# A change to a kernel

A Trainium2 kernel in Tile for eight cores. Each change is traced through the code before it is run; then its result is given, and at the end why.

## The reference

~~~python
import numpy as np
import jax
import jax.numpy as jnp
def _softmax(x, axis=-1):
    return jax.nn.softmax(x, axis=axis)
def _gelu(x):
    return jax.nn.gelu(x, approximate=True)
def _silu(x):
    return jax.nn.silu(x)
def _sigmoid(x):
    return jax.nn.sigmoid(x)
def _layernorm(x, axis=-1, eps=1e-05):
    m = jnp.mean(x, axis=axis, keepdims=True)
    v = jnp.var(x, axis=axis, keepdims=True)
    return (x - m) / jnp.sqrt(v + eps)
def _scatter_add(tgt, idx, src, axis=0):
    return tgt.at[idx].add(src)
def _segment_sum(src, seg, n):
    return jax.ops.segment_sum(src, seg, n)
kernel_name = 'mk_rec_standalone_d1_rec_r8_3a3ae0'
def setup_float32(seed: int=0):
    np.random.seed(seed)
    _w = jnp.asarray
    def _rec_inputs():
        import jax
        import jax.numpy as jnp
        _rk = jax.random.key(0)
        r_x0 = -9.80646e-05 + 1.00041 * jax.random.normal(jax.random.fold_in(_rk, 1), (2048, 128), jnp.float32)
        r_x = 0.00222621 + 0.99962 * jax.random.normal(jax.random.fold_in(_rk, 2), (2048, 128), jnp.float32)
        return (r_x0, r_x)
    r_x0, r_x = _rec_inputs()
    def _L0_rec_setup():
        import jax, jax.numpy as jnp
        import numpy as np
        B, FIELD, H_PREV, H_NEXT = (512, 128, 128, 256)
        key = jax.random.key(0)
        k0, k1, k2, k3 = jax.random.split(key, 4)
        x0 = jax.random.normal(k0, (B, FIELD), dtype=jnp.float32)
        x = jax.random.normal(k1, (B, H_PREV), dtype=jnp.float32)
        fan_in = H_PREV * FIELD
        bound = 1.0 / np.sqrt(fan_in)
        W = jax.random.uniform(k2, (H_NEXT, FIELD, H_PREV), dtype=jnp.float32, minval=-bound, maxval=bound)
        b = jax.random.uniform(k3, (H_NEXT,), dtype=jnp.float32, minval=-bound, maxval=bound)
        return {'x0': x0, 'x': x, 'W': W, 'b': b}
    _L0_rec_all = _L0_rec_setup()
    _L0_rec_in = {k: v for k, v in _L0_rec_all.items() if k in ('W', 'b')}
    del _L0_rec_all
    return {'r_x0': r_x0, 'r_x': r_x, 'L0_rec_W': _L0_rec_in['W'], 'L0_rec_b': _L0_rec_in['b']}
def reference_float32(r_x0, r_x, L0_rec_W, L0_rec_b):
    import jax
    import jax.numpy as jnp
    def _L0_rec_ref(x0, x, W, b):
        import jax, jax.numpy as jnp
        import numpy as np
        B, FIELD, H_PREV, H_NEXT = (512, 128, 128, 256)
        outer = x0[:, :, None] * x[:, None, :]
        out = jnp.einsum('bfp,ofp->bo', outer, W) + b
        return out[:, :, None]
    y = _L0_rec_ref(r_x0, r_x, L0_rec_W, L0_rec_b)
    return y
_drawn_inputs = setup_float32
def setup_float32(seed=0):
    import zlib
    import numpy as np
    out = dict(_drawn_inputs(seed))
    spreads = {}
    factors = {'L0_rec_b': 7.738}
    for name, (base, spread) in spreads.items():
        noise = np.random.default_rng([zlib.crc32(name.encode()), seed]).standard_normal(out[name].shape)
        drawn = base * np.exp(spread * noise) if base else spread * noise
        out[name] = jnp.asarray(drawn.astype(out[name].dtype))
    for name, factor in factors.items():
        out[name] = (out[name] * factor).astype(out[name].dtype)
    return out
def setup_inputs():
    return {k: jnp.asarray(v).astype(jnp.bfloat16) for k, v in setup_float32(0).items()}
def reference(**inputs):
    out = reference_float32(**{k: v.astype(jnp.float32) for k, v in inputs.items()})
    return jax.tree.map(lambda v: v.astype(jnp.bfloat16), out)
~~~

## The kernel

This version passes the check below.

~~~python
from concourse import mybir
from concourse.libnrt import (
    PhysicalAddress,
    get_dma_mask_from_physical,
    logical_to_physical_core_id,
)
B, F, P, O = 2048, 128, 128, 256
N = 8
BL = B // N
T = BL // 128
DIRECT = 7
EARLY = DIRECT - 5
NATURAL = 4
ROWS = [(7, 32), (39, 89)]
SPREADS = [(f, 4) for f in range(7, 39, 4)] + [
    (f, min(8, F - f)) for f in range(39, F, 8)
]
BIAS_AT, REBASE_AT, ADD_FROM = 63, 95, 71
LOADS = [4, 10, 8, 8, 9, 9, 9, 9, 9, 10, 10, 10, 9, 7, 3]
ACCS = [(0, 0, 256), (1, 0, 192), (1, 192, 64)]
SENDS = [(0, 0, 128), (0, 128, 128), (1, 0, 192), (1, 192, 64)]
BF = mybir.dt.bfloat16
F32 = mybir.dt.float32
E = mybir.EngineType
MUL = mybir.AluOpType.mult
ADD = mybir.AluOpType.add
def input_shard_spec():
    rows = (("core_a", "core_b", "hbm"), None)
    return {"r_x0": rows, "r_x": rows}
def steps():
    weights, t = [0.0] * (NATURAL - 1) + [4950.0], 2041.0
    for c, n in enumerate(LOADS):
        t += 41.0 * (c == 5)
        weights += [t + 224.0 * n + 938.0] * n
        t += max(1190.0, 224.0 * n + 280.0) - (0.0 if c else 64.0)
    bcast = max(4091.0, 2041.0 + 224.0 * LOADS[0] + 112.0 + 940.0)
    outer, vector = [1e9] * F, 4490.0
    for f, n in SPREADS:
        bcast += 375.0 + 125.0 * n
        busy = bcast + {BIAS_AT: 531.0, REBASE_AT: 1000.0}.get(f, 0.0)
        vector = max(vector, bcast + 60.0) + 60.0 + 134.5 * n
        outer[f : f + n] = [vector + 168.0] * n
        bcast = busy
    free = 5750.0
    order = [("natural", 0), ("x", 0), ("natural", 1), ("natural", 2)]
    now, done, direct = 3730.0, [DIRECT] * len(ACCS), 0
    def spend(cols, times=1):
        t = now
        for _ in range(times):
            rate = 1.2 if t < 4984.0 else 2.4 if t < 8398.0 else 1.95
            t += cols / rate + (2.5 if rate == 2.4 else 0.0)
        return t
    while min(done) < F:
        if direct < DIRECT and weights[direct] <= now:
            order.append(("direct", direct))
            now = spend(O, 2)
            direct += 1
            if direct == 1:
                order.append(("natural", NATURAL - 1))
                now = spend(128, 2)
            continue
        for a, (_, _, cols) in enumerate(ACCS):
            f = done[a]
            if f < F and max(weights[f], outer[f], free * (a == 2)) <= now:
                last = a == 0 and f == F - LOADS[-1]
                order += [(a, k) for k in range(f, F if last else f + 1)]
                now = spend(cols, F - f if last else 1)
                done[a] = order[-1][1] + 1
                break
        else:
            now += 10.0
    return order
def kernel(tc, ins, outs):
    nc = tc.nc
    x0_d, x_d, w_d, b_d = (
        ins["r_x0"],
        ins["r_x"],
        ins["L0_rec_W"],
        ins["L0_rec_b"],
    )
    out_d = outs[0]
    w_rows = w_d.rearrange("o f p -> o (f p)")
    with (
        tc.sbuf_pool(name="const", bufs=1) as const,
        tc.sbuf_pool(name="wide", bufs=1) as wide,
        tc.sbuf_pool(name="bcp", bufs=3) as bcp,
        tc.sbuf_pool(name="outp", bufs=8) as outp,
        tc.psum_pool(name="acc", bufs=1) as accp,
        tc.psum_pool(name="pb", bufs=6) as pbp,
        tc.manual_schedule(engines={E.PE, E.DVE, E.Activation, E.Pool, E.SP}),
    ):
        ident = const.tile([128, 128], BF, name="ident")
        zero = const.tile([128, 256], BF, name="zero")
        count = const.tile([128, 2, 32], BF, name="count")
        xs = const.tile([128, T, P], BF, name="xs")
        x0s = const.tile([128, T, DIRECT], BF, name="x0s")
        xT = const.tile([P, BL], BF, name="xT")
        x4 = const.tile([P, BL, 4], BF, name="x4")
        x0row = const.tile([128, BL, 90], BF, name="x0row")
        bias = const.tile([128, O], BF, name="bias")
        idle = const.tile([128, 2], BF, name="idle")
        base = const.tile([128, T, O], F32, name="base")
        factor = const.tile([128, T, DIRECT], F32, name="factor")
        w_rows_of = const.tile([128, 2, NATURAL, P], BF, name="w_rows_of")
        natural = const.tile([P, NATURAL, O], BF, name="natural")
        wt, w_of, first_of = [], [natural[:, f, :] for f in range(NATURAL)], []
        for c, n in enumerate(LOADS):
            first_of.append(len(w_of))
            wt.append(wide.tile([P, n, O], BF, name=f"w{c}"))
            w_of += [wt[c][:, i, :] for i in range(n)]
        y = [const.tile([128, O], BF, name=f"y{t}") for t in range(T)]
        every = [const.tile([128, N, O], BF, name=f"every{t}") for t in range(T)]
        acc = [
            accp.tile([128, cols], F32, name=f"acc{a}")
            for a, (_, _, cols) in enumerate(ACCS[:2])
        ]
        def load(c):
            f, n = first_of[c], LOADS[c]
            nc.sync.dma_start_transpose(
                out=wt[c][:], in_=w_rows[:, f * P : (f + n) * P]
            )
        def load_row(k, engine):
            f, n = ROWS[k]
            engine.dma_start(
                out=x0row[k * 32 : k * 32 + 1, :, 0:n],
                in_=x0_d[:, f : f + n].rearrange("(q t) f -> t q f", t=T),
            )
        nc.sync.dma_start(
            out=w_rows_of[:],
            in_=w_d[:, 0:NATURAL, :].rearrange("(h o) f p -> o h f p", h=2),
        )
        for c in range(5):
            load(c)
        nc.scalar.dma_start(out=xs[:], in_=x_d.rearrange("(q t) p -> q t p", t=T))
        load_row(0, nc.scalar)
        nc.vector.memset(zero[:], 0.0)
        nc.scalar.copy(idle[:], zero[:, 0:2])
        nc.vector.memset(count[:, 1, :], 1.0)
        nc.vector.tensor_tensor_scan(
            count[:, 0, :], zero[:, 0:32], count[:, 1, :], 0.0, ADD, ADD
        )
        nc.vector.transpose(count[:, 1, :], count[:, 0, :])
        nc.vector.memset(ident[:], 0.0)
        for q in range(0, 128, 32):
            nc.vector.tensor_tensor(
                ident[q : q + 32, q : q + 32],
                count[q : q + 32, 0, :],
                count[q : q + 32, 1, :],
                mybir.AluOpType.is_equal,
            )
        spare = pbp.tile([128, 512], F32, name="pb")
        for _ in range(11):
            nc.tensor.matmul(
                spare[:, 0:256], zero[:, 0:128], zero[:], start=True, stop=True
            )
        w_tr = [pbp.tile([128, O], BF, name="pb") for _ in range(NATURAL)]
        direct, scaled, biased, outer = [], [], [], [None] * F
        def spread(h):
            n = dict(SPREADS)[h]
            k = max(k for k, (f, _) in enumerate(ROWS) if f <= h)
            m = h - ROWS[k][0]
            row = x0row[32 * k : 32 * k + 1, :, m : m + n]
            few = min(n, 4)
            halves = -(-n // 4)
            bc = bcp.tile([128, halves, BL, 4], BF, name=f"bc{halves}")
            nc.gpsimd.partition_broadcast(
                bc[:, :, :, 0:few], row.rearrange("p b (g k) -> p g b k", k=few)
            )
            if h == BIAS_AT:
                nc.gpsimd.dma_start(out=bias[:], in_=b_d[:].partition_broadcast(128))
            if h == REBASE_AT:
                nc.gpsimd.remote_dma_hostgen_rebase()
            tile = outp.tile([P, halves, BL, 4], BF, name=f"outer{halves}")
            nc.vector.tensor_tensor(
                tile[:, :, :, 0:few],
                bc[:, :, :, 0:few],
                x4[:, :, 0:few].unsqueeze(1).to_broadcast([P, halves, BL, few]),
                MUL,
            )
            outer[h : h + n] = [tile[:, k // 4, :, k % 4] for k in range(n)]
            if h < ADD_FROM:
                return
            if scaled:
                first = scaled.pop()[:] if len(scaled) == DIRECT else base[:]
                nc.vector.tensor_tensor(base[:], first, scaled.pop()[:], ADD)
            elif not biased:
                biased.append(True)
                nc.vector.tensor_tensor(
                    base[:],
                    base[:],
                    bias[:].unsqueeze(1).to_broadcast([128, T, O]),
                    ADD,
                )
        def load_rest():
            nc.vector.memset(x0row[32:33, 0, 0:1], 0.0)
            load_row(1, nc.scalar)
            nc.scalar.copy(wt[5][0:1, 0, 0:2], zero[0:1, 0:2])
            for c in range(5, len(LOADS)):
                load(c)
        def expand():
            for rows, copy in (
                (slice(0, 168), nc.vector.tensor_copy),
                (slice(168, 256), nc.scalar.copy),
            ):
                copy(
                    x4[:, rows, :],
                    xT[:, rows].unsqueeze(2).to_broadcast([P, rows.stop - rows.start, 4]),
                )
        for a, f in steps():
            if a == "natural":
                for h in range(2):
                    nc.tensor.transpose(
                        w_tr[f][:, h * 128 : (h + 1) * 128],
                        w_rows_of[:, h, f, :],
                        ident[:],
                    )
                (nc.scalar.copy if f == 1 else nc.vector.tensor_copy)(w_of[f], w_tr[f][:])
                if f == 0:
                    nc.vector.memset(x0s[0:1, 0, 0:1], 0.0)
                if f == 1:
                    nc.scalar.dma_start(
                        out=x0s[:], in_=x0_d[:, 0:DIRECT].rearrange("(q t) f -> q t f", t=T)
                    )
                if f == 2:
                    expand()
                continue
            if a == "x":
                for t in range(T):
                    tr = pbp.tile([128, 128], BF, name="pb")
                    nc.tensor.transpose(tr[:], xs[:, t, :], ident[:])
                    nc.vector.tensor_copy(xT[:, t * 128 : (t + 1) * 128], tr[:])
                continue
            if a == "direct":
                pb = pbp.tile([128, T, O], F32, name="pb")
                for t in range(T):
                    nc.tensor.matmul(
                        pb[:, t, :],
                        xT[:, t * 128 : (t + 1) * 128],
                        w_of[f],
                        start=True,
                        stop=True,
                    )
                direct.append(pb)
                scaled.append(wide.tile([128, T, O], F32, name=f"scaled{f}"))
                if f < EARLY:
                    nc.scalar.copy(scaled[f][:], pb[:])
                    direct[f] = scaled[f]
                if f == EARLY - 1:
                    load_rest()
                if f + 1 < DIRECT:
                    continue
                nc.scalar.copy(factor[:], x0s[:])
                for k, pb in enumerate(direct):
                    for t in range(T):
                        nc.scalar.mul(
                            scaled[k][:, t, :], pb[:, t, :], factor[:, t, k : k + 1]
                        )
                continue
            if outer[f] is None:
                spread(f)
            t, o, cols = ACCS[a]
            if a == len(acc):
                acc.append(pbp.tile([128, cols], F32, name="pb"))
            parts, into = [(o, cols)], acc[a][:]
            if a == 0 and f >= F - LOADS[-1]:
                if f > F - LOADS[-1]:
                    continue
                parts = [p[1:] for p in SENDS if p[0] == 0]
            for first, n in parts:
                fields = range(f, F if len(parts) > 1 else f + 1)
                if first > o:
                    nc.vector.tensor_tensor(
                        base[:, t, first : first + n],
                        acc[a][:, first : first + n],
                        base[:, t, first : first + n],
                        ADD,
                    )
                    into = pbp.tile([128, n], F32, name="pb")[:]
                for k in fields:
                    if outer[k] is None:
                        spread(k)
                    nc.tensor.matmul(
                        into[:, 0:n],
                        outer[k][:, t * 128 : (t + 1) * 128],
                        w_of[k][:, first : first + n],
                        start=k == DIRECT or (first > o and k == f),
                        stop=k == F - 1,
                    )
                if fields[-1] == F - 1:
                    nc.vector.tensor_tensor(
                        y[t][:, first : first + n],
                        into[:, 0:n],
                        base[:, t, first : first + n],
                        ADD,
                    )
        rows = out_d.rearrange("(r q t) o u -> t q r (o u)", r=N, t=T)
        with tc.collective(
            replica_groups=[list(range(N))],
            shared_outs=[e[:] for e in every],
            sems=2 * T,
        ) as cc:
            for arm in tc.SwitchCoreId([E.Pool, E.SP, E.Activation]):
                me = arm.logical % N
                first = arm.logical - me
                phys = [
                    logical_to_physical_core_id(first + r, arm.node_id_4)
                    for r in range(N)
                ]
                masks = [get_dma_mask_from_physical(p, phys[0]) for p in phys]
                root = PhysicalAddress.from_phys(phys[0], node_id=arm.node_id_4)
                far = [m != masks[0] for m in masks]
                if me:
                    for t, o, cols in SENDS:
                        cc.remote_dma(
                            every[t][:, me, o : o + cols],
                            y[t][:, o : o + cols],
                            remote_sem=cc.sems[2 * t + far[me]],
                            pid=root.pnc,
                            routing_id=root.rid,
                            dma_engine_mask=masks[me],
                        )
                    continue
                cc.wait_entry_barrier(synchronizes=[e[:] for e in every])
                for t in range(T):
                    nc.gpsimd.dma_start(
                        out=rows[t, :, 0, :], in_=y[t][:]
                    )
                    sends = sum(a[0] == t for a in SENDS)
                    for side in (False, True):
                        ranks = [r for r in range(1, N) if far[r] == side]
                        if not ranks:
                            continue
                        cc.wait_inc(
                            cc.sems[2 * t + side],
                            sends * sum(bin(masks[r]).count("1") for r in ranks),
                            acquire=[every[t][:, r, :] for r in ranks],
                        )
                        starts = [r for r in ranks if r - 1 not in ranks]
                        for r in starts:
                            end = r
                            while end in ranks:
                                end += 1
                            nc.sync.dma_start(
                                out=rows[t, :, r:end, :], in_=every[t][:, r:end, :]
                            )
~~~

## The check

Each version is built for the chip and then run in the instruction-level simulator with its race detector on. The run must end, and the outputs must be finite and agree with the reference within bounds. A version can fail by a data race, a semaphore race, a deadlock, NaN or inf, wrong values, a read of memory that it has not written, or a refusal by the build. The simulator fills memory that was never written with NaN and refuses most reads of bytes that still belong to an earlier tile. Tile gives a tile its slot at its first write; tiles of one tag take their slots in the order in which the code first writes them, while other ready work may be reordered; a deadlock over slots is found when the kernel is built.

## Change 1, to the kernel above

~~~diff
--- before.py
+++ after.py
@@ -8,14 +8,14 @@
 N = 8
 BL = B // N
 T = BL // 128
-DIRECT = 7
+DIRECT = 8
 EARLY = DIRECT - 5
 NATURAL = 4
-ROWS = [(7, 32), (39, 89)]
-SPREADS = [(f, 4) for f in range(7, 39, 4)] + [
-    (f, min(8, F - f)) for f in range(39, F, 8)
+ROWS = [(8, 32), (40, 88)]
+SPREADS = [(f, 4) for f in range(8, 40, 4)] + [
+    (f, min(8, F - f)) for f in range(40, F, 8)
 ]
-BIAS_AT, REBASE_AT, ADD_FROM = 63, 95, 71
+BIAS_AT, REBASE_AT, ADD_FROM = 64, 96, 72
 LOADS = [4, 10, 8, 8, 9, 9, 9, 9, 9, 10, 10, 10, 9, 7, 3]
 ACCS = [(0, 0, 256), (1, 0, 192), (1, 192, 64)]
 SENDS = [(0, 0, 128), (0, 128, 128), (1, 0, 192), (1, 192, 64)]
@@ -41,7 +41,7 @@
         vector = max(vector, bcast + 60.0) + 60.0 + 134.5 * n
         outer[f : f + n] = [vector + 168.0] * n
         bcast = busy
-    free = 5750.0
+    free = 6200.0
     order = [("natural", 0), ("x", 0), ("natural", 1), ("natural", 2)]
     now, done, direct = 3730.0, [DIRECT] * len(ACCS), 0
     def spend(cols, times=1):
@@ -96,7 +96,7 @@
         x0s = const.tile([128, T, DIRECT], BF, name="x0s")
         xT = const.tile([P, BL], BF, name="xT")
         x4 = const.tile([P, BL, 4], BF, name="x4")
-        x0row = const.tile([128, BL, 90], BF, name="x0row")
+        x0row = const.tile([128, BL, 88], BF, name="x0row")
         bias = const.tile([128, O], BF, name="bias")
         idle = const.tile([128, 2], BF, name="idle")
         base = const.tile([128, T, O], F32, name="base")
~~~

### Trace

1. The diff, hunk by hunk.
 - `DIRECT = 8` (from 7). `EARLY` becomes 3. It resizes `x0s` and `factor`, adds one `scaled` tile and one `direct` PSUM tile of tag `pb`, and moves the accumulation start to field 8.
 - `ROWS = [(8, 32), (40, 88)]`, with `SPREADS` starting at 8 and 40: slices of `x0row` and the groups that `spread` forms.
 - `BIAS_AT, REBASE_AT, ADD_FROM = 64, 96, 72`: the spreads that issue the bias DMA, the rebase and the base additions.
 - `free = 6200.0`: only the PE order that `steps()` makes for the third accumulator.
 - `x0row` goes from 90 to 88 in its last dimension.

2. Group coverage. Small groups start at 8, 12, ..., 36: eight groups of 4, ending at 40. Large groups start at 40, 48, 56, 64, 72, 80, 88, 96, 104, 112, 120: eleven groups, each `min(8, 128 - f)` = 8, ending at 128. Every field 8..127 is covered once. 64, 96 and 72 are all group starts, so the `h ==` tests do hit. Before the change, 39 + 11*8 = 127 left a twelfth group at 127 with one field; that group is now gone.

3. `x0row` bounds. Row 0 holds 32 columns; row 1, at partition 32, holds 88. The last slice has m = 120 - 40 = 80 and n = 8, ending at 88, exactly the tile. `load_row(1)` writes `0:88` before any read with h >= 40. Each group has `few` = 4 and n a multiple of 4, so `(g k)` divides. No out-of-bounds access follows.

4. SBUF total, bytes per partition, since 2048 is added and 1024 removed.
 - const: ident 256, zero 512, count 128, xs 512, x0s 32, xT 512, x4 2048, x0row 256*88*2 = 45056, bias 512, idle 4, base 2048, factor 64, w_rows_of 2048, natural 2048, y 1024, every 8192. Sum 64996.
 - wide: `LOADS` sums to 124, times 512 = 63488; eight `scaled` at 2048 = 16384. Sum 79872.
 - bcp: 3*(2048 + 4096) = 18432. outp: 8*(2048 + 4096) = 49152.
 - Total 212452; padding idle to 32 bytes gives 212480. The Trainium skill gives 224 KiB active less 16 KiB of descriptor scratch on trn2, 212992. It fits, by a few hundred bytes. With 90 columns it would not have fitted. Whether the builder takes anything further is not printed.

5. PSUM slots: could an eighth direct tile exhaust `pb`? Two banks are `acc0` and `acc1`, six are `pb`. Direct tiles 0, 1 and 2 are copied out at once by `if f < EARLY: nc.scalar.copy(scaled[f][:], pb[:])`, so their slots release. Tiles 3..7 stay until the final multiplications: five slots, the same number as 2..6 before. The sixth serves the `acc[2]` tile; `w_tr[3]` (after direct 0, released by its copy) comes before tiles 3..7 are written. The final multiplications wait on `factor`, hence on the `x0s` DMA, issued at natural 1, not on any later matmul. No cycle appears.

6. Direct weights. Fields 0..3 come from `natural`, 4..7 from `wt[0]` (4 fields), so `w_of[7]` is `wt[0][:, 3, :]`, loaded by the first transpose DMA. `load_rest` now fires after direct 2 instead of 1; it still precedes any read of `wt[5]` or row 1. `x0s` loads columns `0:8`, and `factor[:, t, k : k + 1]` reaches k = 7. The fp32 per-partition scale stays fp32.

7. Accumulation start. `done` begins at 8 for each accumulator, and the first matmul has `start=k == DIRECT`, true at k = 8. The second half of accumulator 0 starts afresh by `first > o and k == f`. At f = 125 the tail runs as before; group 120 supplies 125..127. The flags are right.

8. `outp` reuse. Tag `outer1` has eight tiles in eight slots, so there is no reuse. Tag `outer2` has eleven: group 104 reuses the slot of group 40. That needs all three accumulators past 47 before accumulator 0 issues field 104 on PE. Per field the PE costs about 512/1.95 = 263 ns against weight arrival of about 255 ns, so the third accumulator lags by roughly 17 fields through a long run, well under 56. The later `free` delays its start by at most 450 ns. This estimate was not run entry by entry, but the margin is large.

9. Base additions. The code runs once per `spread(h)` with h >= 72, so at 72, 80, 88, 96, 104, 112, 120: seven calls. Is seven enough for eight scaled tiles and the bias?
 - h = 72: `len(scaled) == DIRECT`, 8, so `first = scaled.pop()[:]`, then a second pop: 6 left.
 - h = 80: `base` plus one pop: 5 left. h = 88: 4. h = 96: 3. h = 104: 2. h = 112: 1. h = 120: 0.
 - The bias sits in `elif not biased`, reached only by a further call with `scaled` empty. There is no eighth call: `spread` runs only when `outer[f] is None`, and group 120 fills through 127.
 Before: calls at 71, 79, 87, 95, 103, 111, 119, 127 were eight, with six used by the seven tiles; the seventh added the bias. Now the bias branch never executes.

10. Does anything else add the bias? `bias` is written by the Pool DMA at h = 64 and is read only in that unreached branch. `y` is `into + base`, and `base` lacks `b`. All eight direct products are included, the last at group 120, before the final `y` additions. So every output is finite and short by exactly `b[o]`.

11. Size. The bound is 1/sqrt(16384) = 1/128, times 7.738: `b` is uniform in about ±0.060, rms 0.035. The output without bias has variance near 16384*(1/128)²/3 = 1/3, rms 0.58. The missing term is about 6% of output rms, constant down each column, far above bf16 rounding of about 0.4%. The check's exact bounds are not printed.

12. Sends and waits depend on `SENDS`, masks and `y`, none of which change; the rebase at h = 96 still occurs once.

13. Weighing. The missing bias is certain on every schedule and stems from the lost group at 127 together with one more `scaled` tile. Space is tight but adds up below the limit, and slot use holds. The forecast is a run that ends with finite outputs lacking the bias and so disagreeing with the reference.

Verdict before the run: it gives wrong values (chance of passing: 4 in 100).

### Result

The version gave wrong values.

~~~text
AssertionError: relative error 5.700529e-02 > 2e-2
assert 0.057005288668512594 < 0.02
~~~

## Trying a fix

Step 9 found it: seven additions leave the bias branch unreached. The relative error 5.700529e-02 against 2e-2 matches step 11's 6%. One repair is an eighth call after the direct tiles exist; `ADD_FROM = 64` supplies it at an existing group start, without altering the grouping.

~~~diff
--- before.py
+++ after.py
@@ -16,5 +16,5 @@
     (f, min(8, F - f)) for f in range(40, F, 8)
 ]
-BIAS_AT, REBASE_AT, ADD_FROM = 64, 96, 72
+BIAS_AT, REBASE_AT, ADD_FROM = 64, 96, 64
 LOADS = [4, 10, 8, 8, 9, 9, 9, 9, 9, 10, 10, 10, 9, 7, 3]
 ACCS = [(0, 0, 256), (1, 0, 192), (1, 192, 64)]
~~~

Calls at 64 through 112 are seven and consume all eight `scaled` tiles; the call at 120 adds the bias, before any final read of `base`. The first addition moves earlier on DVE, but its inputs come from direct products and scalings written before field 64, so no cycle should arise. No tile or space total changes. The remaining risk is a second numerical error hidden under the missing bias, which looks small. Chance of passing: 95 in 100.

The patched version passed the check.

The run confirms that an eighth call, at 64, brings the bias in and leaves no second error above the bound; the patched version was not run on a chip. The patch cures the fault and keeps `DIRECT = 8` with its new groups. It gives up the later start of the additions: the first addition, which takes the last two `scaled` tiles by `pop()`, now stands at group 64. Another place to mend is the `elif`: a separate test for an empty `scaled` would add the bias within call 120.

## Why change 1 failed

The rule comes from the code: `spread` makes at most one addition per call, the first takes two tiles and each later one takes one, so the calls with `h >= ADD_FROM` must be at least as many as the `scaled` tiles, the last of them for the bias. One spare call, at the group of field 127, protected these lines before the change. In change 1 the bias addition is never emitted, so a chip would also return wrong values (not run).

The trace in hindsight. The forecast was right, by the true cause. Steps 9 and 10 decided it and hold, and step 11 sized the loss well. The byte sum in step 4 recounts to 212452, and the limit of about 208 KiB holds. Step 8's lag of "roughly 17 fields" was an estimate, not a run of the order. The check's bound, left open in step 11, is 2e-2. The build and the run reached the comparison, which settles the doubts about SBUF space and slot deadlock for that version; the patched version, with the same tiles, passed.

To carry over. When work is handed out one piece per loop trip behind an `if`/`elif` chain, and a change alters the number of pieces or of trips, recount both to the last trip and confirm that the final branch is still reached.
